# Conditioned-norm gated GELU feed-forward block with quantised down projection and residual

A Trainium2 kernel in raw Bass, and a series of changes to it. Each change is traced through the code, then its result is given.

The kernel walks NB token blocks of TB = 512 columns, and within each block J = 16 hidden tiles, with one unrolled instruction queue per engine. Up-projection weights and activations are split into fp16 high and low parts, and the tensor engine forms the block products in PSUM, either directly or in a form with seven products. The scalar engine applies the GELU gate, squares and copies; the vector engine builds scales, low parts, hidden tiles and rounded values; the Pool engine prepares weight sums and quantises the down weights. The sync queue issues the loads and stores, and several SBUF regions serve more than one purpose over time. Only counted semaphores order the engines, so each wait value assumes a known number of increments before it.

## The inputs

The reference program's inputs, by name, type and shape:

~~~text
x: float32 [4, 1024, 512]
cond_256: float32 [4, 128]
L0_cond_norm_w: float32 [512, 128]
L0_cond_up_w: float32 [4096, 512]
L0_cond_down_w: float32 [512, 2048]
~~~

## The kernel

This version passes the check below. Parts that the changes do not touch are left out, as marked.

~~~python
import math
from contextlib import ExitStack
import concourse.bass as bass
from concourse import mybir
P = 128
ALU = mybir.AluOpType
ACT = mybir.ActivationFunctionType
F32 = mybir.dt.float32
I32 = mybir.dt.int32
FP16 = mybir.dt.float16
BF16 = mybir.dt.bfloat16
AX = mybir.AxisListType
ROUND = 1.5 * 2.0 ** 23
EXPONENT = 0x7F800000
RSQRT_SEED = 0x5F3759DF
W_TOP = 2.0 ** 14
X_TOP = 2.0 ** 8
EPS = 1e-6
QMAX = 127.0
CLIP = 1e-5
OA21 = -1
OA22, OA11, OA12, OS3, OS1, OS2, OS4 = range(7)
XB11, XT1, XT2, XT3, XB21, XB22, XN4, XB12 = range(8)
NOP = 7
# ... lines 25 to 33 left out
):
    T, D = x_rows.shape
    NB, _, cols = x_cols.shape
    C, B = cond_t.shape
    J = up_t.shape[0]
    KT = D // P
    TB = T // NB
    HB = TB // 2
    TT = TB // P
    WJ = 2 * KT * P
    WO = NOP * 2 * P
    WA = 4 * 2 * P
    WS = 4 * 2 * P
    WL = WA + WS
    PAD = 2 * P
    XO = NOP * 2 * HB
    PER_B = NB // B
    DC = WJ // D
    ND = J // DC
    NJ = NB * J
    LS = 4
    RS = 3
    NV = 3
    NG = 2
# ... lines 58 to 60 left out
    S_TILES = 10
    SUM_AT = (3, 5, 6, 8, 9, 11, 12, 14, 17, 19, 31, 32, 35, 36, 39, 40)
    SUM_EARLY = 8
    def in_seven(n):
        return n >= 2 * J or J <= n < J + S_TILES
    def sevens(n):
        return n - 2 * J + S_TILES if n >= 2 * J else min(max(n - J, 0), S_TILES)
    def made(c):
        if c == 0:
            return (XB11, XB12, XB21, XB22)
        if c == 1:
            return (XB11, XB12, XT1, XT2, XT3, XB21, XB22, XN4)
        return (XB11, XT1, XT2, XT3, XB21, XB22, XN4)
    def made_before(c):
        return sum(len(made(k)) for k in range(c))
    def made_at(c, k):
        return made_before(c) + made(c).index(k) + 1
    Q_ORDER = [*range(2, J), 0, 1]
    Q_AT = {j: k for k, j in enumerate(Q_ORDER)}
    Q_FIRST = 3
    Q_COUNT = (2, 1, 1) * 4
    def h_home(b, j):
        return J + j if j < 2 and b % 2 == 1 else j
    with ExitStack() as ctx:
        def sb(name, shape, dt):
            return ctx.enter_context(nc.sbuf_tensor(name, shape, dt))
        def sem(name):
            return ctx.enter_context(nc.semaphore(name))
        lo_dram = nc.dram_tensor("w_lo_dram", [J, P, WL], FP16, kind="Internal").ap()
# ... lines 90 to 139 left out
        ps_v = ctx.enter_context(nc.psum_tensor("ps_v", [P, NV, TB], F32))
        ps_g = ctx.enter_context(nc.psum_tensor("ps_g", [P, NG, TB], F32))
        ps_y = ctx.enter_context(nc.psum_tensor("ps_y", [P, 2, TB], F32))
        ps_m = ctx.enter_context(nc.psum_tensor("ps_m", [P, TB], F32))
# ... lines 144 to 200 left out
        g_ready = sem("g_ready")
        h_ready = sem("h_ready")
        h_abs_ready = sem("h_abs_ready")
        h_max_ready = sem("h_max_ready")
# ... lines 205 to 207 left out
        dequant_ready = sem("dequant_ready")
        scale_rows = sem("scale_rows")
        scaled_ready = sem("scaled_ready")
        q_ready = sem("q_ready")
        round_step = sem("round_step")
        q_act_ready = sem("q_act_ready")
        y_ready = sem("y_ready")
        y_done = sem("y_done")
        RS_STEPS = 11
        def spread_rs_at(c):
            return J // 2 + 1 if c == 1 else (c - 1) * J
        def rsqrt_at(c):
            return {1: 8, 2: 14, 3: J + 12, 4: 2 * J + 15}.get(c, (c - 2) * J + 11)
        def squares_at(c, i):
            return {1: 3, 2: 10, 3: J + 8, 4: 2 * J + 11}.get(c, (c - 2) * J + 6) + i
        def xs_tile(c, i):
            return (c - 1) * TT + i
        def y_tile(c, i):
            return c * TT + i
        def operand(k):
            return {
                XB11: xt[:, 0:2, 0:HB],
                XB12: xt[:, 0:2, HB:TB],
                XT1: ta[:],
                XT2: tb[:],
                XT3: xt[:, 0:2, HB:TB],
                XB21: xt[:, 2:4, 0:HB],
                XB22: xt[:, 2:4, HB:TB],
                XN4: ta[:],
            }[k]
        def x_at(c, k):
            if k == XB12:
                return (XT1 if c == 0 else XN4) * 2 * HB
            return ((c % 2) * NOP + k) * 2 * HB
        def wb(j):
            return PAD + j * WO
        def sum_tile(k):
            if k < SUM_EARLY:
                return w_lo[:, (k % LS) * WL + WA:(k % LS + 1) * WL]
            return xs[:, k % 2, :].bitcast(FP16)
        def sum_store(k):
            if k < SUM_EARLY:
                return sum_stored[k % LS], 16 * (k // LS + 1)
            return sum_stored[LS + k % 2], 16 * ((k - SUM_EARLY) // 2 + 1)
        block = ctx.enter_context(nc.Block())
        @block.sync
        def _(sp):
            def load_up(j):
                if j >= RS:
                    sp.wait_ge(w_ready, j - RS + 1)
                sp.dma_start(raw[j % RS], up_t[j]).then_inc(up_loaded[j % RS], 16)
            def store_lo(j):
                sp.wait_ge(w_ready, j + 1)
                sp.dma_start(lo_dram[j][:, 0:WA], w_lo[:, (j % LS) * WL:(j % LS) * WL + WA]).then_inc(lo_stored[j % LS], 16)
            def load_sum(k):
                if k >= 2:
                    sp.wait_ge(ws_ready, k - 1)
                if k >= S_TILES:
                    sp.wait_ge(dw_ready, J)
                sp.dma_start(sums[:, (k % 2) * WS:(k % 2 + 1) * WS], up_t[k]).then_inc(sum_loaded[k % 2], 16)
            def store_sum(k):
                stored, _ = sum_store(k)
                sp.wait_ge(ws_ready, k + 1)
                sp.dma_start(lo_dram[k][:, WA:WL], sum_tile(k)).then_inc(stored, 16)
            def load_lo(n):
                j = n % J
                sp.wait_ge(val_ready, n - LS + 1)
                at = (n % LS) * WL
                if n < 3 * J:
                    sp.wait_ge(lo_stored[j % LS], 16 * (j // LS + 1))
                if n < J + LS:
                    sp.wait_ge(sum_stored[n % LS], 16 * (SUM_EARLY // LS))
                if in_seven(n):
                    if n < 3 * J:
                        stored, count = sum_store(j)
                        sp.wait_ge(stored, count)
                    sp.dma_start(w_lo[:, at + PAD:at + WL], lo_dram[j][:, PAD:WL]).then_inc(lo_loaded[n % LS], 16)
                else:
                    sp.dma_start(w_lo[:, at:at + WA], lo_dram[j][:, 0:WA]).then_inc(lo_loaded[n % LS], 16)
            def load_xt(c):
                if c >= 1:
                    sp.wait_ge(x_lo_ready, made_before(c) - (1 if c >= 2 else 0))
                sp.dma_start(xt[:].rearrange("p k n -> p (k n)"), x_cols[c]).then_inc(xt_loaded, 16)
            def load_xs(c, i):
                t = xs_tile(c, i)
                if t >= 2:
                    sp.wait_ge(sumsq_ready, t - 1)
                if c in (3, 4) and i < 2:
                    stored, count = sum_store((SUM_EARLY if c == 3 else J - 2) + t % 2)
                    sp.wait_ge(stored, count)
                sp.dma_start(xs[:, t % 2, :], x_rows[c][:, i * D:(i + 1) * D]).then_inc(xs_loaded[t % 2], 16)
            def load_late(k):
                c, i = divmod(NB * TT - 6 + k, TT)
                sp.dma_start(res_late[k], x_rows[c][:, i * D:(i + 1) * D]).then_inc(late_loaded[k], 16)
            def store_late(k):
                u = NB * TT - 6 + k
                c, i = divmod(u, TT)
                sp.wait_ge(y_done, u + 1)
                sp.dma_start(out[c][:, i * D:(i + 1) * D], res_late[k]).then_inc(late_stored, 16)
            def load_res(c, i):
                u = y_tile(c, i)
                if u >= 2:
                    sp.wait_ge(y_stored[u % 2], 16 * (u // 2))
                else:
                    sp.wait_ge(dw_ready, J)
                sp.dma_start(res[:, u % 2, :], x_rows[c][:, i * D:(i + 1) * D]).then_inc(res_loaded[u % 2], 16)
            def store_y(c, i):
                u = y_tile(c, i)
                sp.wait_ge(y_done, u + 1)
                sp.dma_start(out[c][:, i * D:(i + 1) * D], res[:, u % 2, :]).then_inc(y_stored[u % 2], 16)
            def load_down_sum(k):
                if k >= 4:
                    sp.wait_ge(d_summed, k - 3)
                sp.dma_start(down_sum_raw[k % 4], down_t[:, k * WJ:(k + 1) * WJ]).then_inc(down_sum_loaded[k % 4], 16)
            def load_down(k):
                if 2 <= k < 6:
                    sp.wait_ge(ws_ready, S_TILES)
                if k >= 6:
                    sp.wait_ge(dw_ready, k - 5)
                sp.dma_start(down_raw[k % 6], down_t[:, k * D:(k + 1) * D]).then_inc(down_loaded[k % 6], 16)
            sp.dma_start(cond_sb, cond_t).then_inc(consts_loaded, 16)
            sp.dma_start(norm_sb, norm_t).then_inc(consts_loaded, 16)
# ... lines 330 to 336 left out
            for n in range(NJ):
# ... lines 338 to 341 left out
                    store_lo(j)
                    if j == 1:
                        load_xt(1)
                    if 9 <= j < 13:
                        load_down_sum(j - 9)
                for k in range(J):
                    if n == max(SUM_AT[k] - (3 if k < S_TILES else 2), 0):
                        load_sum(k)
                    if n == SUM_AT[k] + 2:
                        store_sum(k)
                if J - 2 <= n < J + 2:
                    load_down_sum(n - J + 6)
                for k in range(J):
                    if n == (J + 2 if k < 2 else J + 5 if k < 6 else J + 3 + k // 2):
                        load_down(k)
                if j == 0 and 1 <= b < NB - 1:
                    load_xt(b + 1)
                for c in range(1, NB):
                    for i in range(TT):
                        if xs_tile(c, i) >= 2 and n == squares_at(c, i) - 1:
                            load_xs(c, i)
                if b >= 1 and j in (13, 14):
                    load_res(b - 1, j - 13)
                if b >= 2 and j < 4:
                    if j in (1, 2):
                        load_res(b - 2, j + 1)
                    store_y(b - 2, j)
                if b == NB - 1 and j in (4, 5, 6):
                    if j == 4:
                        sp.wait_ge(x_lo_ready, made_before(NB))
                    load_late(2 * (j - 4))
                    load_late(2 * (j - 4) + 1)
                if n + 3 >= J and n + 3 < NJ:
                    load_lo(n + 3)
            store_y(NB - 2, 0)
# ... lines 377 to 383 left out
        def _(pe):
            met = set()
            def product(n, op, xop, bank, half, start=False):
                b, j = divmod(n, J)
                if (b, xop) not in met:
                    met.add((b, xop))
                    pe.wait_ge(x_hi_ready, made_at(b, xop))
                    pe.wait_ge(x_lo_ready, made_at(b, xop))
                to = bank[:, half * HB:(half + 1) * HB]
                for kt in range(2):
                    wh = wb(j) + (op * 2 + kt) * P
                    if n == J + S_TILES and op == OA21:
                        wh = kt * P
                    wl = (n % LS) * WL + PAD + (op * 2 + kt) * P
                    xa = x_at(b, xop) + kt * HB
                    hi, lo = x_hi[:, xa:xa + HB], x_lo[:, xa:xa + HB]
                    pe.matmul(to, w_hi[:, wh:wh + P], hi, start=start and kt == 0, stop=False, skip_group_check=True)
                    pe.matmul(to, w_hi[:, wh:wh + P], lo, start=False, stop=False, skip_group_check=True)
                    last = pe.matmul(to, w_lo[:, wl:wl + P], hi, start=False, stop=(kt == 1), skip_group_check=True)
                return last
            def direct_first(n):
                b, j = divmod(n, J)
                if b == 0:
                    pe.wait_ge(w_ready, j + 1)
                else:
                    pe.wait_ge(lo_loaded[n % LS], 16 * ((n - J) // LS + 1))
                    pe.wait_ge(a21_kept, 1)
                if n >= NV:
                    pe.wait_ge(h_ready, n - NV + 1)
                product(n, OA21, XB11, ps_v[:, n % NV, :], 0, start=True)
                product(n, OA21, XB12, ps_v[:, n % NV, :], 1)
                if n >= NG:
                    pe.wait_ge(g_ready, n - NG + 1)
                product(n, OA11, XB11, ps_g[:, n % NG, :], 0, start=True)
                product(n, OA11, XB12, ps_g[:, n % NG, :], 1)
            def direct_second(n):
                product(n, OA12, XB21, ps_g[:, n % NG, :], 0)
                product(n, OA12, XB22, ps_g[:, n % NG, :], 1).then_inc(gate_ready, 1)
                product(n, OA22, XB21, ps_v[:, n % NV, :], 0)
                product(n, OA22, XB22, ps_v[:, n % NV, :], 1).then_inc(val_ready, 1)
            def first_pair(n):
                pe.wait_ge(lo_loaded[n % LS], 16 * ((n - J) // LS + 1))
                if n < 3 * J:
                    pe.wait_ge(ws_ready, n % J + 1)
                if n >= NV:
                    pe.wait_ge(h_ready, n - NV + 1)
                bank = ps_v[:, n % NV, :]
                product(n, OA11, XB11, bank, 0, start=True)
                product(n, OS1, XT1, bank, 1).then_inc(pair_ready, 1)
            def second(n):
                pe.wait_ge(pair_copied, 2 * (sevens(n) + 1))
                product(n, OS2, XT2, ps_v[:, n % NV, :], 0).then_inc(u2_ready, 1)
            def third(n):
                pe.wait_ge(g_seeded, sevens(n) + 1)
                product(n, OS3, XT3, ps_v[:, n % NV, :], 0).then_inc(u3_ready, 1)
            def gates(n):
                bank = ps_g[:, n % NG, :]
                product(n, OA12, XB21, bank, 0)
                product(n, OS4, XB22, bank, 1).then_inc(gate_ready, 1)
            def fourth(n):
                pe.wait_ge(v2_ready, sevens(n) + 1)
                product(n, OA22, XN4, ps_v[:, n % NV, :], 0).then_inc(val_ready, 1)
            def turn(k, column):
                return pe.transpose(ps_y[:, 1, k * P:(k + 1) * P], column.to_broadcast([P, P]), ident[:])
            def turn_peak(j):
                pe.wait_ge(w_clamped, j + 1)
                if j >= 1:
                    pe.wait_ge(w_step, 2 * j - 1)
                turn(j % 2, peak[:, j % 2:j % 2 + 1]).then_inc(w_rows, 1)
            def spread_rs(c):
                pe.wait_ge(rs_ready, c + 1)
                if c >= 1:
                    pe.wait_ge(xn_ready, c * KT)
                if c >= 3:
                    pe.wait_ge(scaled_ready, (c - 2) * J)
                for i in range(TT):
                    last = pe.transpose(ps_m[:, i * P:(i + 1) * P], rs[:, i:i + 1].to_broadcast([P, P]), ident[:])
                last.then_inc(rs_rows, 1)
            def turn_max(b):
                pe.wait_ge(h_max_ready, (b + 1) * J)
                pe.wait_ge(xn_ready, min(b + 3, NB) * KT)
                pe.wait_ge(scaled_ready, b * J)
                for i in range(TT):
                    last = pe.transpose(ps_m[:, i * P:(i + 1) * P], h_max[:, i * P:(i + 1) * P], ident[:])
                last.then_inc(max_rows, 1)
            def spread_scale(b):
                pe.wait_ge(scale_ready, b + 1)
                for i in range(TT):
                    last = pe.transpose(ps_m[:, i * P:(i + 1) * P], row_scale[:, i:i + 1].to_broadcast([P, P]), ident[:])
                last.then_inc(scale_rows, 1)
            def down(b, i):
                if i == 0:
                    pe.wait_ge(q_ready, (b + 1) * J)
                    if b == 0:
                        pe.wait_ge(dw_ready, J)
                if y_tile(b, i) >= 2:
                    pe.wait_ge(y_done, y_tile(b, i) - 1)
                for j in range(J):
                    last = pe.matmul(ps_y[:, i % 2, :], q[:, j * TB + i * P:j * TB + (i + 1) * P],
                                     dw[:, j * D:(j + 1) * D], start=(j == 0), stop=(j == J - 1))
                last.then_inc(y_ready, 1)
            pe.wait_ge(consts_loaded, 32)
            for kt in range(KT):
                last = pe.matmul(ps_y[:, 0, kt * B:(kt + 1) * B], norm_sb[:, kt * P:(kt + 1) * P], cond_sb,
                                 start=True, stop=True)
            last.then_inc(cs_matmul, 1)
            pe.wait_ge(ident_ready, 2)
            pe.wait_ge(cs_peak, 1)
            turn(2, peak[:, 2:3]).then_inc(cs_rows, 1)
            pe.wait_ge(cs_step, 2)
            turn_peak(0)
            spread_rs(0)
            turn_peak(1)
            for n in range(NJ + 1):
                b, j = divmod(n, J)
                seven, seven_before = n < NJ and in_seven(n), n >= 1 and in_seven(n - 1)
                if seven:
                    first_pair(n)
                elif n < NJ:
                    direct_first(n)
                if seven_before:
                    third(n - 1)
                    gates(n - 1)
                if seven:
                    second(n)
                if seven_before:
                    fourth(n - 1)
                if n < NJ and not seven:
                    direct_second(n)
                if b == 0 and j + 2 < J:
                    turn_peak(j + 2)
                if n == NJ:
                    break
                if n == J + 3:
                    pe.wait_ge(d_sum_ready, 1)
                    turn(3, d_sum[:]).then_inc(d_rows, 1)
# ... lines 520 to 536 left out
            def last_down(j, i):
                return pe.matmul(banks[i], q_last[:, j * TB + i * P:j * TB + (i + 1) * P],
                                 dw[:, j * D:(j + 1) * D], start=(j == 0), stop=(j == J - 1))
            def quantized(j):
                if j % 2 == 0:
                    pe.wait_ge(q_ready, (NB - 1) * J + j // 2 + 1)
                else:
                    pe.wait_ge(q_act_ready, (j + 1) // 2)
# ... lines 545 to 555 left out
        def _(act):
            def copies(n):
                act.wait_ge(pair_ready, sevens(n) + 1)
                act.wait_ge(g_ready, n - NG + 1)
                act.copy(ps_g[:, n % NG, 0:HB], ps_v[:, n % NV, 0:HB]).then_inc(pair_copied, 1)
                if sevens(n) >= 2:
                    act.wait_ge(v2_ready, sevens(n) - 1)
                act.copy(p5[:, sevens(n) % 2, :], ps_v[:, n % NV, HB:TB]).then_inc(pair_copied, 1)
            def gelu(n):
                act.wait_ge(gate_ready, n + 1)
                if n < J:
                    act.wait_ge(w_unscaled, n + 1)
                if n >= 3:
                    act.wait_ge(h_max_ready, n - 2)
                act.activation(g[:, n % 3, :], ps_g[:, n % NG, :], ACT.Gelu,
                               scale=w_unscale[:, n % J:n % J + 1]).then_inc(g_ready, 1)
            def absolute(n):
                b, j = divmod(n, J)
                at = h_home(b, j) * TB
                act.wait_ge(h_ready, n + 1)
                act.activation(g[:, n % 3, :], h[:, at:at + TB], ACT.Abs).then_inc(h_abs_ready, 1)
            def square(c, i):
                if i == 0 and c >= 1:
                    act.wait_ge(rs_ready, c)
                if c == 0:
                    act.wait_ge(xs_first_loaded, 16)
                    tile, done = xs_first[:, i * D:(i + 1) * D], sumsq_first
                else:
                    t = xs_tile(c, i)
                    act.wait_ge(xs_loaded[t % 2], 16 * (t // 2 + 1))
                    tile, done = xs[:, t % 2, :], sumsq_ready
                act.activation(tile, tile, ACT.Square, accum_out=sumsq[:, i:i + 1]).then_inc(done, 1)
            def high(c, k):
                if k in (XB11, XB12):
                    act.wait_ge(xn_ready, c * KT + 2)
                elif k in (XB21, XB22):
                    act.wait_ge(xn_ready, c * KT + 4)
                else:
                    act.wait_ge(t_ready, (c - 1) * 4 + {XT1: 1, XT2: 2, XT3: 3, XN4: 4}[k])
                if c >= 2:
                    act.wait_ge(val_ready, 2 * J if (c, k) == (2, XN4) else (c - 1) * J)
                at = x_at(c, k)
                act.copy(x_hi[:, at:at + 2 * HB].rearrange("p (a n) -> p a n", a=2), operand(k)).then_inc(x_hi_ready, 1)
            def weight_bound(j):
                act.wait_ge(up_loaded[j % RS], (j // RS + 1) * 16)
                if j >= 2:
                    act.wait_ge(w_rows, j - 1)
                act.activation(junk[j % 2], raw[j % RS], ACT.Abs,
                               accum_out=peak[:, j % 2:j % 2 + 1]).then_inc(w_peak, 1)
            def weight_high(j):
                act.wait_ge(w_scaled, j + 1)
                act.activation(w_hi[:, wb(j) - PAD:wb(j) - PAD + WA], raw[j % RS], ACT.Copy,
                               scale=w_scale[:, j:j + 1]).then_inc(w_hi_ready, 1)
            def keep_a21():
                act.wait_ge(val_ready, 1)
                act.wait_ge(w_hi_ready, S_TILES + 1)
                act.copy(w_hi[:, 0:PAD], w_hi[:, wb(S_TILES) - PAD:wb(S_TILES)]).then_inc(a21_kept, 1)
            def sum_high(k):
                if k == S_TILES - 1:
                    act.wait_ge(a21_kept, 1)
                act.wait_ge(s_step, 4 * (k + 1))
                act.wait_ge(val_ready, k + 2 if k < S_TILES else J + min(k + 2, J))
                act.activation(w_hi[:, wb(k) + WA - PAD:wb(k) + WO], sums[:, (k % 2) * WS:(k % 2 + 1) * WS], ACT.Copy,
                               scale=w_scale[:, k:k + 1]).then_inc(ws_hi_ready, 1)
            def sum_down(k):
                act.wait_ge(down_sum_loaded[k % 4], (k // 4 + 1) * 16)
                if k >= 2:
                    act.wait_ge(d_summed, k - 1)
                act.activation(junk[k % 2], down_sum_raw[k % 4], ACT.Abs,
                               accum_out=d_sums[:, k:k + 1]).then_inc(d_summed, 1)
            def low_down(k):
                act.wait_ge(d_pass, 2 * k + 2)
                act.activation(dw[:, k * D:(k + 1) * D], down_raw[k % 6], ACT.Copy, bias=-ROUND).then_inc(dw_ready, 1)
            square(0, 0)
            square(0, 1)
            weight_bound(0)
            weight_bound(1)
            weight_high(0)
            high(0, XB11)
            high(0, XB12)
            high(0, XB21)
            high(0, XB22)
            for n in range(NJ + 2):
                b, j = divmod(n, J)
                if n < NJ and in_seven(n):
# ... lines 641 to 691 left out
            for j in range(1, J, 2):
                at = h_home(NB - 1, j) * TB
                act.wait_ge(scaled_ready, (NB - 1) * J + j + 1)
                act.activation(h[:, at:at + TB], h[:, at:at + TB], ACT.Copy, bias=ROUND).then_inc(round_step, 1)
                act.wait_ge(round_step, (j + 1) // 2)
                act.activation(q_last[:, j * TB:(j + 1) * TB], h[:, at:at + TB], ACT.Copy,
                               bias=-ROUND).then_inc(q_act_ready, 1)
        @block.gpsimd
        def _(pool):
            pool.memset(ident[:], 0.0).then_inc(ident_ready, 1)
            pool.wait_ge(ident_ready, 1)
            pool.affine_select(out=ident[:], in_=ident[:], compare_op=ALU.not_equal, fill=1.0, base=0,
                               pattern=[[-1, P]], channel_multiplier=1).then_inc(ident_ready, 1)
            def sum_weights(k):
                a21, a22, a11, a12 = [sums[:, (k % 2) * WS + i * 2 * P:(k % 2) * WS + (i + 1) * 2 * P] for i in range(4)]
                pool.wait_ge(sum_loaded[k % 2], (k // 2 + 1) * 16)
                pool.tensor_tensor(a22, a21, a22, ALU.add).then_inc(s_step, 1)
                pool.wait_ge(s_step, 4 * k + 1)
                pool.tensor_tensor(a21, a11, a21, ALU.subtract).then_inc(s_step, 1)
                pool.wait_ge(s_step, 4 * k + 2)
                pool.tensor_tensor(a11, a22, a11, ALU.subtract).then_inc(s_step, 1)
                pool.wait_ge(s_step, 4 * k + 3)
                pool.tensor_tensor(a12, a12, a11, ALU.subtract).then_inc(s_step, 1)
            def weight_clamp(j):
                pool.wait_ge(w_peak, j + 1)
                at = peak[:, j % 2:j % 2 + 1]
                pool.tensor_scalar(at, at, 2.0 ** -100, 2.0 ** 110, ALU.max, ALU.min).then_inc(w_clamped, 1)
            def weight_unscale(j):
                pool.wait_ge(w_scaled, j + 1)
                if j == 0:
                    pool.wait_ge(cs_step, 5)
                pool.tensor_scalar(w_unscale[:, j:j + 1], p2[:, j % 2:j % 2 + 1], cs_unscale[:], None,
                                   ALU.mult).then_inc(w_unscaled, 1)
            def quantize_down(k):
                part = down_raw[k % 6]
                pool.wait_ge(down_loaded[k % 6], (k // 6 + 1) * 16)
                pool.tensor_scalar(part, part, d_scale[:], ROUND, ALU.mult, ALU.add).then_inc(d_pass, 1)
                pool.wait_ge(d_pass, 2 * k + 1)
                pool.tensor_scalar(part, part, ROUND + 1.0, ROUND - 1.0, ALU.min, ALU.max).then_inc(d_pass, 1)
            weight_clamp(0)
            weight_clamp(1)
            weight_unscale(0)
            for n in range(SUM_AT[-1]):
                if n + 1 < J:
                    weight_unscale(n + 1)
                if n + 2 < J:
                    weight_clamp(n + 2)
                for k in range(J):
                    if n + 1 == SUM_AT[k]:
                        sum_weights(k)
                if n == J + 4:
                    pool.wait_ge(d_scale_ready, 1)
                    for k in range(J):
                        quantize_down(k)
        @block.vector
        def _(dve):
            def power_of_two(slot, step, count, top, scale):
                a, p = peak_all[:, slot:slot + 1], p2[:, slot:slot + 1]
                dve.wait_ge(step, count)
                dve.tensor_scalar(p.bitcast(I32), a.bitcast(I32), EXPONENT, None, ALU.bitwise_and).then_inc(step, 1)
                dve.wait_ge(step, count + 1)
                return dve.tensor_scalar(scale.bitcast(I32), p.bitcast(I32), -1.0,
                                         float((254 << 23) + int(math.log2(top)) * (1 << 23)), ALU.mult, ALU.add)
            def weight_scale(j):
                slot = j % 2
                dve.wait_ge(w_rows, j + 1)
                dve.tensor_reduce(peak_all[:, slot:slot + 1], ps_y[:, 1, slot * P:(slot + 1) * P], AX.X,
                                  ALU.max).then_inc(w_step, 1)
                if j >= 2:
                    dve.wait_ge(w_unscaled, j - 1)
                power_of_two(slot, w_step, 2 * j + 1, W_TOP, w_scale[:, j:j + 1]).then_inc(w_scaled, 1)
            def weight_low(j):
                dve.wait_ge(w_scaled, j + 1)
                dve.wait_ge(w_hi_ready, j + 1)
                if j >= LS:
                    dve.wait_ge(val_ready, j - LS + 1)
                    dve.wait_ge(lo_stored[j % LS], 16 * (j // LS))
                dve.scalar_tensor_tensor(out=w_lo[:, (j % LS) * WL:(j % LS) * WL + WA], in0=raw[j % RS],
                                         scalar=w_scale[:, j:j + 1], in1=w_hi[:, wb(j) - PAD:wb(j) - PAD + WA],
                                         op0=ALU.mult, op1=ALU.subtract).then_inc(w_ready, 1)
            def sum_low(k):
                dve.wait_ge(ws_hi_ready, k + 1)
                if LS <= k < SUM_EARLY:
                    stored, count = sum_store(k - LS)
                    dve.wait_ge(stored, count)
                if k >= SUM_EARLY:
                    dve.wait_ge(sumsq_ready, 2 * TT if k < S_TILES else 3 * TT)
                if k >= SUM_EARLY + 2:
                    stored, count = sum_store(k - 2)
                    dve.wait_ge(stored, count)
                dve.scalar_tensor_tensor(out=sum_tile(k), in0=sums[:, (k % 2) * WS:(k % 2 + 1) * WS],
                                         scalar=w_scale[:, k:k + 1], in1=w_hi[:, wb(k) + WA - PAD:wb(k) + WO],
                                         op0=ALU.mult, op1=ALU.subtract).then_inc(ws_ready, 1)
# ... lines 785 to 813 left out
            def norm(c, kt):
                dve.wait_ge(rs_rows, c + 1)
                dve.wait_ge(xt_loaded, (c + 1) * 16)
                at = kt * B + c // PER_B
                dve.scalar_tensor_tensor(out=xt[:, kt, :], in0=xt[:, kt, :], scalar=cs[:, at:at + 1], in1=ps_m[:],
                                         op0=ALU.mult, op1=ALU.mult).then_inc(xn_ready, 1)
            def difference(c, k):
# ... lines 821 to 828 left out
                elif k == XT3:
                    dve.wait_ge(t_ready, before + 1)
                    if c == 1:
                        dve.wait_ge(x_lo_ready, made_at(c, XB12))
                    dve.tensor_tensor(xt[:, 0:2, HB:TB], xt[:, 2:4, HB:TB], xt[:, 0:2, HB:TB],
                                      ALU.subtract).then_inc(t_ready, 1)
                else:
                    dve.wait_ge(t_ready, before + 2)
                    dve.wait_ge(x_lo_ready, made_at(c, XT1))
                    dve.tensor_tensor(ta[:], xt[:, 2:4, 0:HB], tb[:], ALU.subtract).then_inc(t_ready, 1)
            def low(c, k):
                at = x_at(c, k)
                dve.wait_ge(x_hi_ready, made_at(c, k))
                dve.tensor_tensor(x_lo[:, at:at + 2 * HB].rearrange("p (a n) -> p a n", a=2), operand(k),
                                  x_hi[:, at:at + 2 * HB].rearrange("p (a n) -> p a n", a=2),
                                  ALU.subtract).then_inc(x_lo_ready, 1)
            def seed_gate(n):
                dve.wait_ge(u2_ready, sevens(n) + 1)
                dve.tensor_tensor(ps_g[:, n % NG, HB:TB], ps_v[:, n % NV, 0:HB], p5[:, sevens(n) % 2, :],
                                  ALU.add).then_inc(g_seeded, 1)
            def second_val(n):
                dve.wait_ge(u3_ready, sevens(n) + 1)
                dve.tensor_tensor(ps_v[:, n % NV, HB:TB], ps_v[:, n % NV, 0:HB], p5[:, sevens(n) % 2, :],
                                  ALU.add).then_inc(v2_ready, 1)
            def hidden(n):
                b, j = divmod(n, J)
                at = h_home(b, j) * TB
                dve.wait_ge(val_ready, n + 1)
                dve.wait_ge(g_ready, n + 1)
                if b >= 1 and j >= 2:
                    dve.wait_ge(q_ready, (b - 1) * J + Q_AT[j] + 1)
                if b >= 2 and j < 2:
                    dve.wait_ge(q_ready, (b - 2) * J + Q_AT[j] + 1)
                dve.scalar_tensor_tensor(out=h[:, at:at + TB], in0=ps_v[:, n % NV, :],
                                         scalar=w_unscale[:, j:j + 1], in1=g[:, n % 3, :],
                                         op0=ALU.mult, op1=ALU.mult).then_inc(h_ready, 1)
            def peak_of(n):
                b, j = divmod(n, J)
                dve.wait_ge(h_abs_ready, n + 1)
                if j == 0:
                    if b >= 1:
                        dve.wait_ge(max_rows, b)
                    dve.tensor_copy(h_max[:], g[:, n % 3, :]).then_inc(h_max_ready, 1)
                else:
                    dve.wait_ge(h_max_ready, n)
                    dve.tensor_tensor(h_max[:], g[:, n % 3, :], h_max[:], ALU.max).then_inc(h_max_ready, 1)
            def row_scales(b):
                dve.wait_ge(max_rows, b + 1)
                dve.tensor_reduce(row_max[:], ps_m[:].rearrange("p (i n) -> p i n", i=TT), AX.X,
                                  ALU.max).then_inc(row_step, 1)
                dve.wait_ge(row_step, 3 * b + 1)
                dve.tensor_scalar(row_max[:], row_max[:], CLIP, None, ALU.max).then_inc(row_step, 1)
                dve.wait_ge(row_step, 3 * b + 2)
                dve.reciprocal(row_rec[:], row_max[:]).then_inc(row_step, 1)
                dve.wait_ge(row_step, 3 * b + 3)
                dve.tensor_scalar(row_scale[:], row_rec[:], QMAX, None, ALU.mult).then_inc(scale_ready, 1)
            def row_dequant(b):
                if b == 0:
                    dve.wait_ge(d_step, 5)
                dve.tensor_scalar(dequant[:, b % 2, :], row_max[:], 1.0 / QMAX, d_mean[:], ALU.mult,
                                  ALU.mult).then_inc(dequant_ready, 1)
            def scaled(b, j):
                at = h_home(b, j) * TB
                dve.wait_ge(scale_rows, b + 1)
                dve.tensor_tensor(h[:, at:at + TB], h[:, at:at + TB], ps_m[:], ALU.mult).then_inc(scaled_ready, 1)
            def rounded(b, j, to):
                at = h_home(b, j) * TB
                dve.wait_ge(scaled_ready, b * J + (Q_AT[j] if b < NB - 1 else j) + 1)
                if 1 <= b < NB - 1:
                    dve.wait_ge(y_ready, b * TT)
                dve.tensor_scalar(to[:, j * TB:(j + 1) * TB], h[:, at:at + TB], ROUND, ROUND, ALU.add,
                                  ALU.subtract).then_inc(q_ready, 1)
# ... lines 901 to 915 left out
            dve.wait_ge(cs_step, 1)
            dve.tensor_reduce(peak[:, 2:3], cs_raw, AX.X, ALU.max, apply_absolute_value=True).then_inc(cs_peak, 1)
            dve.wait_ge(cs_rows, 1)
            dve.tensor_reduce(peak_all[:, 2:3], ps_y[:, 1, 2 * P:3 * P], AX.X, ALU.max).then_inc(cs_step, 1)
# ... lines 920 to 943 left out
            for n in range(NJ + 2):
# ... lines 945 to 947 left out
                if b == 0 and j + 1 < J:
                    weight_scale(j + 1)
                if n >= 2:
                    hidden(n - 2)
                if b == 0:
                    for k in range(J):
                        if n == SUM_AT[k] + 1:
                            sum_low(k)
                    if j + 1 < J:
                        weight_low(j + 1)
                if 1 <= n < NJ + 1 and in_seven(n - 1):
                    second_val(n - 1)
                if n >= 2:
                    peak_of(n - 2)
                if b >= 2 and j < 4 and n < NJ:
                    residual(b - 2, j, ps_y[:, j % 2, :])
                k = j - Q_FIRST
                tiles = []
                if 1 <= b < NB and 0 <= k < len(Q_COUNT):
                    tiles = Q_ORDER[sum(Q_COUNT[:k]):sum(Q_COUNT[:k + 1])]
                for t in tiles:
                    scaled(b - 1, t)
                if n < NJ and in_seven(n):
                    seed_gate(n)
                for t in tiles:
                    rounded(b - 1, t, q)
                if b == 0:
                    if j == 10:
                        norm(1, 0)
                        norm(1, 1)
                    if j == 11:
                        norm(1, 2)
                        norm(1, 3)
                    if j == 12:
                        difference(1, XT1)
                        difference(1, XT2)
                        low(1, XB11)
                        low(1, XB12)
                    if j == 13:
                        difference(1, XT3)
                        low(1, XT1)
                    if j == 14:
                        difference(1, XN4)
                        low(1, XT2)
                        low(1, XT3)
                    if j == 15:
                        low(1, XB21)
                        low(1, XB22)
                        low(1, XN4)
                if n == 2 * J:
                    low(2, XN4)
                for k in range(J):
                    if b >= 1 and n == SUM_AT[k] + 1:
                        sum_low(k)
                if b == 1 and j == 2:
                    dve.wait_ge(d_summed, ND)
                    dve.tensor_reduce(d_sum[:], d_sums[:], AX.X, ALU.add).then_inc(d_sum_ready, 1)
                if b == 1 and j == 4:
                    dve.wait_ge(d_rows, 1)
                    dve.tensor_copy(d_one[:], ps_y[:, 1, 3 * P:3 * P + 1]).then_inc(d_step, 1)
                    dve.wait_ge(d_step, 1)
                    dve.tensor_scalar(ps_y[:, 1, 3 * P:4 * P], ps_y[:, 1, 3 * P:4 * P], d_one[:], None,
                                      ALU.subtract).then_inc(d_step, 1)
                    dve.wait_ge(d_step, 2)
                    dve.tensor_reduce(d_total[:], ps_y[:, 1, 3 * P:4 * P], AX.X, ALU.add).then_inc(d_step, 1)
# ... lines 1013 to 1056 left out
def kernel(x, cond_256, L0_cond_norm_w, L0_cond_up_w, L0_cond_down_w):
# ... lines 1058 to 1064 left out
    FF = down.shape[1]
    TB, KT, J = 512, D // 128, FF // 128
# ... lines 1067 to 1077 left out
    for name, a in laid.items():
        a = _np.ascontiguousarray(a)
        arrays[f"in_{name}_dram"] = a
        args.append(nc.dram_tensor(f"in_{name}_dram", a.shape, _mybir.dt.from_np(a.dtype), kind="ExternalInput").ap())
    args.append(nc.dram_tensor("out_0_dram", rows.shape, _mybir.dt.float32, kind="ExternalOutput").ap())
# ... lines 1083 to 1086 left out
~~~

## The check

Each version is built for the chip and then run in the instruction-level simulator with its race detector on. The run must end, and the outputs must be finite and agree with the reference within bounds. A version can fail by a data race (a PSUM bank conflict among them), a semaphore race, a deadlock, NaN or inf, wrong values, a read of memory that it has not written, or a refusal by the build. The simulator fills memory that was never written with NaN and refuses most reads of bytes that still belong to an earlier tile.

## Change 1, to the kernel above

~~~diff
--- before.py
+++ after.py
@@ -308,8 +308,6 @@
                 u = y_tile(c, i)
                 if u >= 2:
                     sp.wait_ge(y_stored[u % 2], 16 * (u // 2))
-                else:
-                    sp.wait_ge(dw_ready, J)
                 sp.dma_start(res[:, u % 2, :], x_rows[c][:, i * D:(i + 1) * D]).then_inc(res_loaded[u % 2], 16)
             def store_y(c, i):
                 u = y_tile(c, i)
~~~

The change removes the wait on dw_ready from load_res for the first two tiles, so that those loads carry no wait of their own. Two things are to be checked: whether the sync queue has passed a wait for dw_ready at J in load_sum before it issues load_res(0, 0), and whether every earlier user of the bytes of res has finished when those loads write.

`load_res(b - 1, j - 13)` first runs at b == 1, j == 13, which is n == 29. Higher in the same iteration the loop over k reaches load_sum(10), since SUM_AT[10] - 2 is 31 - 2 = 29. There k equals S_TILES, so `sp.wait_ge(dw_ready, J)` is executed for 16. The Trainium skill's page "DMA: Bandwidth & Descriptors" says that a semaphore wait happens on the issuing sequencer before dispatch. Both load_res(0, 0) and load_res(0, 1), at n == 30, are therefore issued after it. dw_ready only rises, so the removed wait named a count already passed.

quantize_down(k) adds two to d_pass, low_down(k) waits for `2 * k + 2`, and its activation adds one to dw_ready when it has read its slot. At 16, all 32 Pool passes and all sixteen reads of down_raw are finished, whichever slots lie under res. The last load_down is issued at n == 26 and has been consumed as well. What has finished before the first write of res is thus what the removed wait required, and tiles with u >= 2 keep their wait on y_stored.

Verdict: it passes the check.

Result: the version passed the check.

## Change 2, to the kernel above

~~~diff
--- before.py
+++ after.py
@@ -625,7 +625,7 @@
                                accum_out=d_sums[:, k:k + 1]).then_inc(d_summed, 1)
             def low_down(k):
                 act.wait_ge(d_pass, 2 * k + 2)
-                act.activation(dw[:, k * D:(k + 1) * D], down_raw[k % 6], ACT.Copy, bias=-ROUND).then_inc(dw_ready, 1)
+                act.activation(dw[:, k * D:(k + 1) * D], down_raw[k % 2], ACT.Copy, bias=-ROUND).then_inc(dw_ready, 1)
             square(0, 0)
             square(0, 1)
             weight_bound(0)
@@ -723,8 +723,8 @@
                 pool.tensor_scalar(w_unscale[:, j:j + 1], p2[:, j % 2:j % 2 + 1], cs_unscale[:], None,
                                    ALU.mult).then_inc(w_unscaled, 1)
             def quantize_down(k):
-                part = down_raw[k % 6]
-                pool.wait_ge(down_loaded[k % 6], (k // 6 + 1) * 16)
+                part = down_raw[k % 2]
+                pool.wait_ge(down_loaded[k % 2], (k // 2 + 1) * 16)
                 pool.tensor_scalar(part, part, d_scale[:], ROUND, ALU.mult, ALU.add).then_inc(d_pass, 1)
                 pool.wait_ge(d_pass, 2 * k + 1)
                 pool.tensor_scalar(part, part, ROUND + 1.0, ROUND - 1.0, ALU.min, ALU.max).then_inc(d_pass, 1)
~~~

The change makes quantize_down and low_down index down_raw by k % 2, and quantize_down wait on down_loaded[k % 2] with counts for two slots, while load_down keeps six. Two things are to be checked: whether down_loaded[k % 2] reaches every count that quantize_down waits for, and whether down_raw[k % 2] holds tile k, as load_down placed it, until low_down(k) has read it.

load_down(k) raises down_loaded[k % 6], so down_loaded[0] is raised only by k = 0, 6 and 12, and ends at 48. quantize_down(2) waits there for 32, which load_down(6) supplies after dw_ready reaches 1. quantize_down(3) gets its 32 on down_loaded[1] from load_down(7), after dw_ready reaches 2. quantize_down(4) waits for down_loaded[0] at 48, and only load_down(12) can supply it.

On the sync queue load_down(12) stands behind load_down(10), whose `sp.wait_ge(dw_ready, k - 5)` asks for 5. Pool has finished tiles 0 to 3, so d_pass is 8. That admits low_down(0) to low_down(3), and dw_ready stops at 4. low_down(4) needs d_pass at 10, which quantize_down(4) would give. Pool waits for sync, sync for the scalar engine, and the scalar engine for Pool: a deadlock.

Slot contents are a second fault. At quantize_down(2), down_raw[0] holds tile 6, while tile 2 lies in down_raw[2]. The values would be wrong, but the circle closes before any output can be compared.

Verdict: it deadlocks.

Result: the version deadlocked.

~~~text
DeadlockException: Deadlock detected!
simulate(): machine quiescent with 43 timeline(s) still parked — deadlock:
  core 0 I-10214: parked on SemWait { wait: SyncWait { sync_type: semaphore, id: 189, ant_name: Some("h_abs_ready"), wait_mode: sem_ge_imm, wait_value: Some(23), wait_reg: None }, receive_overhead_ns: 11 }
  core 0 I-2026: parked on DeviceAcquire { device: Engine { engine: PE, component: WAIT_STAGE }, role: OTHER, parts: DeviceParts { mask: 65535, mode: 0 } }
  core 0 I-2026: parked on SemWait { wait: SyncWait { sync_type: semaphore, id: 180, ant_name: Some("pair_copied"), wait_mode: sem_ge_imm, wait_value: Some(18), wait_reg: None }, receive_overhead_ns: 29 }
  core 0 I-2027: parked on DeviceAcquire { device: Engine { engine: PE, component: WAIT_STAGE }, role: OTHER, parts: DeviceParts { mask: 65535, mode: 0 } }
[cut]
~~~

## Change 3, on top of change 1

~~~diff
--- before.py
+++ after.py
@@ -358,8 +358,8 @@
                     for i in range(TT):
                         if xs_tile(c, i) >= 2 and n == squares_at(c, i) - 1:
                             load_xs(c, i)
-                if b >= 1 and j in (13, 14):
-                    load_res(b - 1, j - 13)
+                if b >= 1 and j in (12, 13):
+                    load_res(b - 1, j - 12)
                 if b >= 2 and j < 4:
                     if j in (1, 2):
                         load_res(b - 2, j + 1)
~~~

The change moves the first two load_res calls of each block one iteration earlier, to j of 12 and 13. Two things are to be checked: whether load_res(0, 0) still follows a wait on the sync queue for dw_ready at J, such as that in load_sum(S_TILES), and whether quantize_down and low_down have finished with any down_raw bytes that res shares before res is written.

`load_res(b - 1, j - 12)` issues load_res(0, 0) at n == J + 12 = 28. load_sum(10), with its wait for dw_ready at 16, is called at n == SUM_AT[10] - 2 = 29, one iteration later. In the version it starts from, load_res has no wait for u < 2. The highest dw_ready count that sync has waited for is then the one in load_down(15), at n == 26: `k - 5` = 10. The waits after it, in load_xs(3, 3) and load_lo, name sumsq_ready, val_ready and lo_stored, none of which counts a down tile.

dw_ready at 10 stands for ten low_down calls and d_pass at 20. Tile 12 uses down_raw[0], as 12 % 6 is 0; quantize_down(12) rewrites that slot twice after down_loaded[0] reaches 48, and low_down(12) then reads it. The original wait in load_res guarded storage, since x_rows is a plain input: the ws_ready wait in load_down ties slots 2 to 5 to sums, so the two res tiles share bytes with slots 0 and 1, in slot order the first with down_raw[0].

The DMA therefore writes res with nothing ordering it after Pool's passes over tile 12 (or over tile 13, should slot 1 lie there), which is a data race. load_res(0, 1), at n == 29, still follows load_sum(10).

Verdict: it fails with a data race.

Result: the version failed with a data race.

~~~text
RaceCondition: Single-core race (core 0)
WRITE(res) without proper synchronization with prior op WRITE(res) which is Pool instruction #104, but this WRITE is only synchronized with Pool instructions through #99. The current op is SDMA packets on HWDGE queue of SP (qSPDynamicHW) engines 0,1,2,3,4,5,6,7,8,9,10,11,12,13,14,15 (#109 on engine 0).
Prior Instruction I-9536 :  PL TensorScalarPtr wait:S[down_loaded0]>=48 out=[dt.float32@res_set:[[1024, 128], [1, 512]]] in=[dt.float32@res_set:[[1024, 128], [1, 512]], dt.float32@d_scale_set:[[1, 128], [1, 1]], 12582912] op0=AluOpType.mult reverse0=False op1=AluOpType.add reverse1=False apply_transpose=False is_tensor_scalar_addr=False is_scalar_tensor_tensor=False is_tensor_tensor_scan=False negate_second_output=False  update:S[d_pass]++1
[cut]
~~~
